# A change to a kernel

A Trainium2 kernel in raw Bass. Each change is traced through the code before it is run; then its result is given, and at the end why.

## The inputs

From the reference program:

~~~python
kernel_name = 'mk_gnn_resnorm_d2_gnn_r32_75f28a'
~~~

The reference program's inputs, by name, type and shape:

~~~text
x: float32 [3125, 128]
src: int32 [100000]
dst: int32 [100000]
edge_type_16: int32 [100000]
edge_weight: float32 [100000]
L0_gnn_W: float32 [128, 128]
L0_gnn_b: float32 [128]
L0_gnn_gamma: float32 [128]
L0_gnn_beta: float32 [128]
L1_gnn_W_rel: float32 [3, 16, 128, 128]
L1_gnn_b_rel: float32 [3, 128]
L1_gnn_W_loop: float32 [3, 128, 128]
L1_gnn_W_gat: float32 [3, 128, 128]
L1_gnn_attn_l: float32 [3, 4, 32]
L1_gnn_attn_r: float32 [3, 4, 32]
L1_gnn_b_gat: float32 [3, 128]
L1_gnn_W_fuse: float32 [256, 128]
L1_gnn_b_fuse: float32 [128]
L1_gnn_W_gate: float32 [129, 128]
L1_gnn_b_gate: float32 [128]
~~~

## The kernel

This version passes the check below. Parts that the changes do not touch are left out, as marked.

~~~python
import numpy as np
import concourse.bass as bass
from concourse import mybir
from contextlib import ExitStack
F32 = mybir.dt.float32
I32 = mybir.dt.int32
BF16 = mybir.dt.bfloat16
F16 = mybir.dt.float16
ALU = mybir.AluOpType
ACT = mybir.ActivationFunctionType
AX = mybir.AxisListType.X
D = 128
N = 3125
E = 100000
R = 16
H = 4
DH = D // H
L = 3
P = 125
TILES = E // P
KT = 4
PASSES = TILES // KT
NP = 5
TS = NP * KT
RING = (0, 1, 2, 0, 1)
SUPERS = PASSES // NP
W = 20
RC = R * W
HC = H * W
CH = 500
CHUNKS = -(-N // CH)
NPAD = CHUNKS * CH
CT = CH // P
PARTS = 3
SPLIT = D + H
ROW = SPLIT + PARTS * D // 2
SR = 100
SC = E // SR
SK = SC // P
HK = SK // 2
NR = -(-N // W)
FAR = 1.0e30
NONE = -1.0e28
WIDE = 60.0
WEIGHT_LOADS = 12 + 2 * L
EPS = 1e-5
SLOPE = 0.2
def spread(ap, dim, n):
    ap = ap.unsqueeze(dim)
    shape = list(ap.shape)
    shape[dim] = n
    return ap.broadcast_to(shape)
def build(nc, x, src, dst, etype, eweight, w0, b0, gamma, beta, wrel, brel, wloop, wgat,
          attnl, attnr, bgat, wfuse, bfuse, wgate, bgate, out, tables, x1_dram, most_dram):
    ctx = ExitStack()
    with ctx:
        def sb(name, shape, dt=F32):
            return ctx.enter_context(nc.sbuf_tensor(name, shape, dt))
        def psum(name, shape):
            return ctx.enter_context(nc.psum_tensor(name, shape, F32))
        def sem(name):
            return ctx.enter_context(nc.semaphore(name))
# ... lines 63 to 77 left out
        BREL, BGAT = 8, 8 + L
# ... lines 79 to 83 left out
        src_t = sb("src_t", [P, TILES], I32)
        gmin0 = sb("gmin0", [P, PASSES])
        gbase = sb("gbase", [P, PASSES])
        base_i = sb("base_i", [P, SUPERS, 8], I32)
        rounds_f = sb("rounds_f", [P, 2])
        rounds_i = sb("rounds_i", [P, 1], I32)
# ... lines 90 to 112 left out
        att_flat = att[:, :, :, :, :].rearrange("p a t h w -> p (a t h w)")
        gspan, base_f = att_flat[:, 0:PASSES], att_flat[:, PASSES:2 * PASSES]
        score_f = score.rearrange("p t h w -> p t (h w)")
        mwin = sb("mwin", [P, 2, H, W])
        small = sb("small", [128, 160])
        mwin_f = mwin[:, :, :, :].rearrange("p a h w -> p a (h w)")
        el_wide = small[:, 110:111].bitcast(I32)
        head_of, win_of = small[0:HC, 40:40 + H], small[0:HC, 50:50 + W]
        most_col, most_rhs = small[0:HC, 100:101], small[0:HC, 75:75 + W]
        most_el = acc[0:H, 0, :]
        hstage = sb("hstage", [128, CH])
# ... lines 124 to 130 left out
        bank = [psum(f"bank{i}", [128, 512]) for i in range(8)]
        s = {}
        def S(name):
            if name not in s:
                s[name] = sem(name)
            return s[name]
        edges_loaded, weights_loaded = S("edges_loaded"), S("weights_loaded")
        wrel_loaded, x_loaded, table_written = S("wrel_loaded"), S("x_loaded"), S("table_written")
        gathered = [sem(f"gathered{i}") for i in range(NP)]
        block = ctx.enter_context(nc.Block())
        seq = lambda a: a.rearrange("(p n) -> p n", p=SR)
        col = lambda a: a.rearrange("(d a) -> d a", a=1)
        @block.sync
        def _(sp):
            for i, a in enumerate((dst, etype, src)):
                sp.dma_start(seq_i[i], seq(a)).then_inc(edges_loaded, 16)
            ld_w = [(w0t[:, :], w0), (wfuse_sb[:, :, :], wfuse.rearrange("(a d) o -> d a o", a=2)),
                    (wgate_sb[:, :], wgate[0:D, :]),
                    (wloop_sb[:, :, :], wloop.rearrange("l d o -> d l o")),
# ... lines 150 to 168 left out
            sp.wait_ge(S("x_transposed"), N // P)
            sp.sem_inc(S("tab_free"), 1)
            sp.wait_ge(S("rounds_set"), 1)
            rounds = sp.value_load(rounds_i[0:1, 0:1], min_val=1, max_val=NR)
            wide = sp.alloc_register("wide")
            sp_bases = [sp.alloc_register(f"window{i}") for i in range(NP)]
            for l in range(L):
# ... lines 176 to 178 left out
                for c in range(CHUNKS):
# ... lines 180 to 182 left out
                    sp.wait_ge(table_written, 16 * (l * CHUNKS + c + 1))
                    sp.sem_inc(S("tab_free"), 1)
                if l == 0:
                    sp.dma_start(x1_dram, h_t[:, :]).then_inc(S("x1_saved"), 16)
                sp.wait_ge(S("el_wide_set"), l + 1)
                sp.nop(nofuse=True)
                sp.load(wide, el_wide[0:1, :])
                with sp.If_eq(wide, 1):
                    sp.wait_ge(S(f"most_ready{l}"), 1)
                    sp.dma_start(most_dram, most_el).then_inc(S(f"most_saved{l}"), 16)
                    sp.wait_ge(S(f"most_saved{l}"), 16)
                    sp.nop(nofuse=True)
                    with sp.Fori(0, rounds) as j:
                        sp.wait_ge(S(f"bases_set{l}"), j + 1)
                        sp.nop(nofuse=True)
                        with sp.Fori(0, SUPERS) as sp_no:
                            sp.load(sp_bases, base_i[0:1, bass.ds(sp_no, 1), 0:NP])
                            for i in range(NP):
                                at = sp.snap(sp_bases[i], min_val=0, max_val=N)
                                sp.wait_ge(S(f"window_used{l}"), (j * SUPERS + sp_no) * NP + i)
                                sp.nop(nofuse=True)
                                sp.dma_start(mwin[:, 0, :, :],
                                             most_dram[:, bass.ds(at, W)].unsqueeze(0).broadcast_to([P, H, W])
                                             ).then_inc(S(f"window_loaded{l}"), 16)
            sp.wait_ge(S("x1_saved"), 16)
            sp.wait_ge(S("sums_ready"), L + 1)
            sp.dma_start(er_b[:, 0, :], x1_dram).then_inc(S("x1_back"), 16)
            for c in range(CHUNKS):
                tiles = min(CT, N // P - c * CT)
# ... lines 212 to 214 left out
                sp.wait_ge(S("out_written"), 16 * (c + 1))
                sp.sem_inc(S("tab_free"), 1)
        @block.gpsimd
        def _(pool):
            nc.gpsimd.iota(iota_i, [[1, RC]], base=0, channel_multiplier=0).then_inc(S("iotas"), 1)
            nc.gpsimd.iota(pidx_i[:, :], [[0, 1]], base=0, channel_multiplier=1).then_inc(S("iotas"), 1)
            nc.gpsimd.memset(ones[:, :], 1.0).then_inc(S("ones_set"), 1)
            nc.gpsimd.memset(mean_w[:, :], 1.0 / D).then_inc(S("ones_set"), 1)
            nc.gpsimd.memset(eps[:, :], EPS).then_inc(S("passes_done"), NP)
            pool.wait_ge(S("rounds_set"), 1)
            wide = pool.alloc_register("wide")
            rounds = pool.value_load(rounds_i[0:1, 0:1], min_val=1, max_val=NR)
            pool.wait_ge(S("edges_tiled"), 6)
            for stage_no in range(L + 1):
                l = stage_no - 1
                table = x if stage_no == 0 else tables[l]
                width = D if stage_no == 0 else ROW
                if stage_no:
                    pool.wait_ge(table_written, 16 * CHUNKS * stage_no)
                    pool.wait_ge(S("el_wide_set"), stage_no)
                    pool.nop(nofuse=True)
                    pool.load(wide, el_wide[0:1, :])
                    with pool.If_eq(wide, 1):
                        with pool.Fori(0, rounds) as j:
                            with pool.Fori(0, PASSES) as g:
                                pool.wait_ge(S(f"most_cols{l}"), j * PASSES + g)
                                nc.gpsimd.tensor_copy(idx[:, 0:KT], src_t[:, bass.ds(g * KT, KT)]
                                                      ).then_inc(S(f"most_idx{l}"), 1)
                                pool.wait_ge(S(f"most_idx{l}"), j * PASSES + (g + 1))
                                pool.nop(nofuse=True)
                                for t in range(KT):
                                    pool.indirect_dma_start(
                                        rows[:, t, 0:width], None, table[:, :],
                                        bass.IndirectOffsetOnAxis(ap=idx[:, t:t + 1], axis=0)
                                    ).then_inc(S(f"most_gathered{l}"), 16)
                with pool.Fori(0, rounds) as j:
                    with pool.Fori(0, SUPERS) as sp_no:
                        q = pool.snap((rounds * stage_no + j) * SUPERS + sp_no)
                        for i in range(NP):
                            t0 = i * KT
                            pool.wait_ge(S("passes_done"), q * NP + (i + 1))
                            nc.gpsimd.tensor_copy(idx[:, t0:t0 + KT],
                                                  src_t[:, bass.ds(sp_no * TS + t0, KT)]).then_inc(S("idx_set"), 1)
                            pool.wait_ge(S("idx_set"), q * NP + (i + 1))
                            pool.nop(nofuse=True)
                            for t in range(t0, t0 + KT):
                                pool.indirect_dma_start(
                                    rows[:, t, 0:width], None, table[:, :],
                                    bass.IndirectOffsetOnAxis(ap=idx[:, t:t + 1], axis=0)
                                ).then_inc(gathered[i], 16)
        @block.tensor
        def _(pe):
            def mm(o, a, b, start=True, stop=True):
                return nc.tensor.matmul(o, a, b, start=start, stop=stop)
            pe.wait_ge(S("ident_set"), 1)
            for a in range(3):
                pe.wait_ge(S("edges_float"), a + 1)
                for half in range(2):
                    if a:
                        pe.wait_ge(S("edges_tiled"), 2 * (a - 1) + half + 1)
# ... lines 275 to 287 left out
            pe.wait_ge(S("weight_rows"), 1)
            mm(bank[4][:, 0:1], ones[0:SR, :], small[0:SR, 8:9]).then_inc(S("weight_total"), 1)
            for n in range(N // P):
                pe.wait_ge(S(f"x_loaded{n % 2}"), 16 * (n // 2 + 1))
# ... lines 292 to 296 left out
            wide = pe.alloc_register("wide")
            rounds = pe.value_load(rounds_i[0:1, 0:1], min_val=1, max_val=NR)
            def norm(i):
                pe.wait_ge(S("norm_in"), i + 1)
                mm(bank[2][:, 0:CH], mean_w[:, :], stage[0]).then_inc(S("norm_mean"), 1)
                pe.wait_ge(S("norm_square"), i + 1)
                mm(bank[3][:, 0:CH], mean_w[:, :], stage[2]).then_inc(S("norm_var"), 1)
            def new_table(c, l):
# ... lines 305 to 316 left out
                pe.wait_ge(S("table_rows"), l * CHUNKS + c + 1)
                pe.nop(nofuse=True)
            def project(stage_no, qa):
                pe.wait_ge(S("agg_kept"), qa * NP + 2 * stage_no)
                pe.wait_ge(S("part_ready"), qa + stage_no)
                for r in range(R):
                    mm(bank[4][:, 0:NP * W], wrel_sb[:, r, :], agg[:, :, r * W:(r + 1) * W],
                       r == 0, r == R - 1)
                for h in range(H):
                    m = mm(bank[5][h * DH:(h + 1) * DH, 0:NP * W],
                           wgat_sb[:, stage_no - 1, h * DH:(h + 1) * DH],
                           agg[:, :, RC + h * W:RC + (h + 1) * W])
                m.then_inc(S("projected"), 1)
            for stage_no in range(L + 1):
                if stage_no:
                    pe.wait_ge(wrel_loaded, 16 * stage_no)
                    pe.wait_ge(S("el_max"), stage_no)
                    nc.tensor.transpose(bank[5][0:2 * H, 0:P], small[0:P, 0:2 * H], ident[0:P, 0:P]
                                        ).then_inc(S("el_max_t"), 1)
                    pe.wait_ge(S("el_diag"), stage_no)
                    mm(bank[6][0:P, 0:2 * H], ones[0:2 * H, 0:P], small[0:2 * H, 20:20 + 2 * H]
                       ).then_inc(S("el_max_b"), 1)
                    pe.wait_ge(S("el_wide_set"), stage_no)
                    pe.nop(nofuse=True)
                    pe.load(wide, el_wide[0:1, :])
                    l = stage_no - 1
                    with pe.If_eq(wide, 1):
                        with pe.Fori(0, rounds) as j:
                            with pe.Fori(0, PASSES) as g:
                                pe.wait_ge(S(f"most_cols{l}"), j * PASSES + (g + 1))
                                nc.tensor.transpose(bank[7][0:HC, 0:P], mwin_f[:, 0, :], ident[0:P, 0:P]
                                                    ).then_inc(S(f"most_turned{l}"), 1)
                                pe.wait_ge(S(f"most_spread{l}"), j * PASSES + (g + 1))
                                mm(bank[6][0:H, 0:W], head_of, most_rhs).then_inc(S(f"most_heads{l}"), 1)
                    pe.wait_ge(S("zeros_set"), stage_no)
                    for k in (RING[3], RING[4], 3):
                        m = mm(bank[k][:, 0:RC + HC], ones[:, :], agg_flat[:, 0:RC + HC])
                    m.then_inc(S("banks_zeroed"), 1)
                with pe.Fori(0, rounds) as j:
                    with pe.Fori(0, SUPERS) as sp_no:
                        q = pe.snap((rounds * stage_no + j) * SUPERS + sp_no)
                        if stage_no == 0:
                            pe.wait_ge(S("hits_set"), q + 1)
                            pe.wait_ge(S("sum_kept"), q + 1)
                            for i in range(NP):
                                pe.wait_ge(gathered[i], (q + 1) * (16 * KT))
                                for t in range(KT):
                                    m = mm(bank[0][:, i * W:(i + 1) * W], rows[:, i * KT + t, 0:D],
                                           far[:, i * KT + t, :], t == 0, t == KT - 1)
                                m.then_inc(S("passes_done"), 1)
                        else:
                            qa = pe.snap((rounds * (stage_no - 1) + j) * SUPERS + sp_no)
                            for i in range(NP):
                                pe.wait_ge(gathered[i], (q + 1) * (16 * KT))
                                pe.wait_ge(S("onehots"), qa * NP + (i + 1))
                                pe.wait_ge(S("agg_kept"), qa * NP + (2 * (stage_no - 1) + (1, 2, 2, 3, 4)[i]))
                                for t in range(KT):
                                    for k in range(PARTS):
                                        c0 = 2 * SPLIT + k * D
                                        mm(bank[RING[i]][:, 0:RC], rows_b[:, i * KT + t, c0:c0 + D],
                                           rel[:, RING[i], t, :], t == 0 and k == 0, t == KT - 1 and k == PARTS - 1)
                                pe.wait_ge(S("weights_set"), qa * NP + (i + 2))
                                for t in range(KT):
                                    mm(bank[RING[i]][:, RC:RC + HC], rows[:, i * KT + t, 0:D],
# ... lines 381 to 383 left out
                                for t in range(KT):
                                    m = mm(bank[3][:, i * HC:(i + 1) * HC], ones[0:P, :],
                                           wts[:, RING[i], t, :], t == 0, t == KT - 1)
                                m.then_inc(S("passes_done"), 1)
                                if i == 0:
                                    project(stage_no, qa)
                if stage_no:
                    project(stage_no, pe.snap(rounds * (SUPERS * stage_no)))
                if stage_no == 0:
                    with pe.Fori(0, CHUNKS) as c:
# ... lines 394 to 397 left out
                        new_table(c, 0)
                else:
                    l = stage_no - 1
                    fb = l * CHUNKS
                    with pe.Fori(0, CHUNKS) as c:
# ... lines 403 to 405 left out
                        pe.wait_ge(S("branches"), c + (fb + 1))
                        mm(bank[1][:, 0:CH], wfuse_sb[:, 0, :], stage[0], True, False)
                        mm(bank[1][:, 0:CH], wfuse_sb[:, 1, :], stage[1], False, True).then_inc(S("fused"), 1)
                        if l == 0:
                            pe.wait_ge(S("gate_in"), c + 1)
                            mm(bank[2][:, 0:CH], wgate_sb[:, :], stage[2]).then_inc(S("gated"), 1)
                        if l < L - 1:
                            new_table(c, l + 1)
                        else:
                            norm(c + 2 * CHUNKS)
                            pe.wait_ge(S("final_ready"), c + 1)
# ... lines 417 to 420 left out
                            pe.wait_ge(S("final_kept"), c + 1)
                            pe.nop(nofuse=True)
        @block.vector
        def _(dve):
            v = nc.vector
            def linker(name, base=0):
                n = [0]
                def link(ins):
                    n[0] += 1
                    ins.then_inc(S(name), 1)
                    dve.wait_ge(S(name), base + n[0])
                return link
# ... lines 433 to 448 left out
            two = seq_f[0].rearrange("p (a n) -> p a n", a=2)
            v.tensor_reduce(small[0:SR, 0:2], two, AX, ALU.min)
            link(v.tensor_reduce(small[0:SR, 2:4], two, AX, ALU.max))
            link(v.tensor_tensor(small[0:SR, 4:6], small[0:SR, 2:4], small[0:SR, 0:2], ALU.subtract))
            scale = [1.0, float(W), 1.0]
            dsts = [dst_t, ety_t, src_t]
# ... lines 455 to 462 left out
            for k, c in enumerate((0, 1, 4, 5)):
                v.tensor_scalar(seq_f[2][:, k * SR:(k + 1) * SR], ident[0:SR, 0:SR], small[0:SR, c:c + 1], None,
                                ALU.mult).then_inc(S("span_diag"), 1)
            dve.wait_ge(S("spans_spread"), 1)
# ... lines 467 to 477 left out
            link(v.tensor_copy(w0t[:, :], bank[3][:, 0:D]))
            v.tensor_reduce(small[0:SR, 8:9], er_flat[0:SR, NPAD + 6 * SC:NPAD + 7 * SC], AX, ALU.add
                            ).then_inc(S("weight_rows"), 1)
            dve.wait_ge(S("weight_total"), 1)
# ... lines 482 to 493 left out
            wide = dve.alloc_register("wide")
            rounds = dve.value_load(rounds_i[0:1, 0:1], min_val=1, max_val=NR)
            def norm(i):
                dve.wait_ge(S("norm_mean"), i + 1)
                v.tensor_tensor(stage[1], stage[0], bank[2][:, 0:CH], ALU.subtract).then_inc(S("norm_centred"), 1)
                dve.wait_ge(S("norm_deviation"), i + 1)
                v.reciprocal(stage[4], stage[4]).then_inc(S("norm_reciprocal"), 1)
                dve.wait_ge(S("norm_reciprocal"), i + 1)
            def new_table(c, k0):
# ... lines 503 to 515 left out
                dve.wait_ge(S("er_kept"), (c + (k0 + 1)) * H)
                dve.nop(nofuse=True)
            for n, name in enumerate(("part_kept", "sum_kept", "part_ready", "weights_set")):
                v.memset(small[0:1, 120 + n:121 + n], 0.0).then_inc(S(name), 1)
            def add_part(n3, addr, name, base, done):
                lk = linker(name, base)
                for i in range(NP):
                    a = acc[:, 0:n3, bass.ds(addr[i], W)]
                    ins = v.tensor_tensor(a, a, part[:, 0:n3, i * W:(i + 1) * W], ALU.add)
                    if i < NP - 1:
                        lk(ins)
                ins.then_inc(S(done), 1)
            cur = [dve.alloc_register(f"base{i}") for i in range(NP)]
            prev = [dve.alloc_register(f"prev{i}") for i in range(NP)]
            def values(regs):
                return [dve.snap(r_, min_val=0, max_val=N) for r_ in regs]
            def start_round(name, j, keyed):
                nk = 7 if keyed else 3
                lk = linker(name, j * (nk + 1))
                lk(v.tensor_scalar(base_f, gbase[:, :], float(N), None, ALU.min))
                lk(v.tensor_copy(base_i[:, :, 0:NP], base_f.rearrange("p (s a) -> p s a", a=NP)))
                lk(v.tensor_tensor(ld[:, :].rearrange("p (a b) -> p a b", b=KT),
                                   dst_t[:, :].rearrange("p (a b) -> p a b", b=KT),
                                   spread(gbase[:, :], 2, KT), ALU.subtract))
                if keyed:
                    lk(v.tensor_scalar(relkey[:, :], ld[:, :], -(W - 1) / 2.0, None, ALU.add))
                    lk(v.tensor_tensor(relkey[:, :], relkey[:, :], relkey[:, :], ALU.mult))
                    lk(v.tensor_scalar(relkey[:, :], relkey[:, :], (W / 2.0) ** 2, 1.0e5, ALU.is_gt, ALU.mult))
                    lk(v.tensor_tensor(relkey[:, :], relkey[:, :], ld[:, :], ALU.add))
                    v.tensor_tensor(relkey[:, :], relkey[:, :], ety_t[:, :], ALU.add)
                dve.nop(nofuse=True)
            def end_round(name, j, keyed):
                nk = 7 if keyed else 3
                v.tensor_scalar(gbase[:, :], gbase[:, :], float(W), None, ALU.add).then_inc(S(name), 1)
                dve.wait_ge(S(name), j * (nk + 1) + (nk + 1))
                dve.nop(nofuse=True)
            def find_most(l):
                lk = linker(f"most_start{l}")
                lk(v.tensor_reduce(head_of, ident[0:HC, 0:HC].rearrange("p (h w) -> p h w", w=W), AX, ALU.add))
                lk(v.tensor_reduce(win_of, ident[0:HC, 0:HC].rearrange("p (h w) -> p w h", w=W), AX, ALU.add))
                lk(v.memset(most_el, -FAR))
                lk(v.tensor_copy(gbase[:, :], gmin0[:, :]))
                with dve.Fori(0, rounds) as j:
                    start_round(f"most_round{l}", j, False)
                    with dve.Fori(0, SUPERS) as sp_no:
                        ql = dve.snap(j * SUPERS + sp_no)
                        dve.load(cur, base_i[0:1, bass.ds(sp_no, 1), 0:NP])
                        bases = values(cur)
                        lk = linker(f"most_steps{l}", ql * (2 + 2 * NP))
                        lk(v.tensor_tensor(far[:, :, :], spread(iota[0:P, 0:W], 1, TS),
                                           spread(ld[:, bass.ds(sp_no * TS, TS)], 2, W), ALU.not_equal))
                        lk(v.tensor_scalar(far[:, :, :], far[:, :, :], -FAR, None, ALU.mult))
                        for i in range(NP):
                            n = dve.snap(ql * NP + i)
                            dve.wait_ge(S(f"most_gathered{l}"), (n + 1) * (16 * KT))
                            lk(v.tensor_tensor(raw, spread(far[:, i * KT:(i + 1) * KT, :], 2, H),
                                               spread(rows[:, 0:KT, D:D + H], 3, W), ALU.add))
                            v.tensor_reduce(mwin_f[:, 0, :], raw_f.rearrange("p t c -> p c t"), AX, ALU.max
                                            ).then_inc(S(f"most_cols{l}"), 1)
                            dve.wait_ge(S(f"most_turned{l}"), n + 1)
                            lk(v.tensor_reduce(most_col, bank[7][0:HC, 0:P], AX, ALU.max))
                            v.tensor_scalar(most_rhs, win_of, most_col, None, ALU.mult
                                            ).then_inc(S(f"most_spread{l}"), 1)
                            dve.wait_ge(S(f"most_heads{l}"), n + 1)
                            a = acc[0:H, 0, bass.ds(bases[i], W)]
                            v.tensor_tensor(a, a, bank[6][0:H, 0:W], ALU.max).then_inc(S(f"most_kept{l}"), 1)
                            dve.wait_ge(S(f"most_kept{l}"), n + 1)
                        dve.nop(nofuse=True)
                    end_round(f"most_round{l}", j, False)
                v.tensor_scalar(most_el, most_el, NONE, None, ALU.max).then_inc(S(f"most_ready{l}"), 1)
                dve.wait_ge(S(f"most_saved{l}"), 16)
                lk = linker(f"most_end{l}")
                lk(v.memset(most_el, 0.0))
            def sweep(stage_no, exact):
                l = stage_no - 1
                lk = linker("sweep_start", stage_no)
                lk(v.tensor_copy(gbase[:, :], gmin0[:, :]))
                with dve.Fori(0, rounds) as j:
                    jl = dve.snap(rounds * l + j) if stage_no else j
                    start_round("rounds_layer" if stage_no else "rounds_first", jl, stage_no > 0)
                    if exact:
                        v.memset(small[0:1, 130:131], 0.0).then_inc(S(f"bases_set{l}"), 1)
                    with dve.Fori(0, SUPERS) as sp_no:
                        q = dve.snap((rounds * stage_no + j) * SUPERS + sp_no)
                        ql = dve.snap(j * SUPERS + sp_no)
                        dve.load(cur, base_i[0:1, bass.ds(sp_no, 1), 0:NP])
                        bases = values(cur)
                        ld_s = spread(ld[:, bass.ds(sp_no * TS, TS)], 2, W)
                        cols_w = spread(iota[0:P, 0:W], 1, TS)
                        if stage_no == 0:
                            dve.wait_ge(S("passes_done"), (q + 1) * NP)
                            v.tensor_tensor(far[:, :, :], cols_w, ld_s, ALU.is_equal
                                            ).then_inc(S("hits_set"), 1)
                            dve.wait_ge(S("sum_ready"), q + 1)
                            add_part(1, bases, "added0", ql * (NP - 1), "sum_kept")
                        else:
                            qa = dve.snap((rounds * l + j) * SUPERS + sp_no)
                            lk = linker("far_steps", qa * 2)
                            lk(v.tensor_tensor(far[:, :, :], cols_w, ld_s, ALU.not_equal))
                            lk(v.tensor_scalar(far[:, :, :], far[:, :, :], -FAR, None, ALU.mult))
                            for i in range(NP):
                                g0 = i * KT
                                lk = linker("score_steps", (qa * NP + i) * 3)
                                er_w = er_b[0:P, :, bass.ds(bases[i], W)]
                                dve.wait_ge(gathered[i], (q + 1) * (16 * KT))
                                v.tensor_tensor(raw, spread(far[:, g0:g0 + KT, :], 2, H),
                                                spread(rows[:, g0:g0 + KT, D:D + H], 3, W), ALU.add)
                                most = mwin[:, 0, :, :] if exact else spread(gmx[:, :], 2, W)
                                if exact:
                                    dve.wait_ge(S(f"window_loaded{l}"), ((ql * NP) + (i + 1)) * 16)
                                lk(v.tensor_tensor(mwin[:, 0, :, :], er_w, most, ALU.add))
                                v.tensor_tensor(raw, raw, spread(er_w, 1, KT), ALU.add)
                                lk(v.scalar_tensor_tensor(out=mwin[:, 1, :, :], in0=mwin[:, 0, :, :], scalar=SLOPE,
                                                          in1=mwin[:, 0, :, :], op0=ALU.mult, op1=ALU.max))
                                if exact:
                                    v.memset(small[0:1, 131:132], 0.0).then_inc(S(f"window_used{l}"), 1)
                                dve.wait_ge(S("weights_set"), qa * NP + (i + 1))
                                lk(v.scalar_tensor_tensor(out=score_f, in0=raw_f, scalar=SLOPE, in1=raw_f,
                                                          op0=ALU.mult, op1=ALU.max))
                                v.tensor_tensor(score_f, score_f,
                                                spread(mwin[:, 1, :, :].rearrange("p h w -> p (h w)"), 1, KT),
                                                ALU.subtract).then_inc(S("scores_set"), 1)
                                dve.wait_ge(S("passes_done"), q * NP + (4, 5, 5, 6, 7)[i])
                                for t in range(KT):
                                    ins = v.tensor_scalar(rel[:, RING[i], t, :], iota16[:, :],
                                                          relkey[:, bass.ds(sp_no * TS + (g0 + t), 1)], None,
                                                          ALU.is_equal)
                                ins.then_inc(S("onehots"), 1)
# ... lines 644 to 647 left out
                            for a, b in zip(prev, bases):
                                dve.reg_mov(a, b)
                    end_round("rounds_layer" if stage_no else "rounds_first", jl, stage_no > 0)
            for stage_no in range(L + 1):
                l = stage_no - 1
                if stage_no:
                    lk = linker("largest_el", (stage_no - 1) * 6)
                    dve.wait_ge(S("el_kept"), CHUNKS * stage_no)
                    els = el_all[:, 0:N // P, :].rearrange("p n h -> p h n")
                    v.tensor_reduce(small[0:P, 0:H], els, AX, ALU.max)
                    lk(v.tensor_reduce(small[0:P, 8:8 + H], els, AX, ALU.min))
                    v.tensor_scalar(small[0:P, H:2 * H], small[0:P, 8:8 + H], -1.0, None, ALU.mult
                                    ).then_inc(S("el_max"), 1)
                    v.memset(agg_flat[:, :], 0.0).then_inc(S("zeros_set"), 1)
                    dve.wait_ge(S("el_max_t"), stage_no)
                    lk(v.tensor_reduce(small[0:2 * H, 16:17], bank[5][0:2 * H, 0:P], AX, ALU.max))
                    v.tensor_scalar(small[0:2 * H, 20:20 + 2 * H], ident[0:2 * H, 0:2 * H], small[0:2 * H, 16:17],
                                    None, ALU.mult).then_inc(S("el_diag"), 1)
                    dve.wait_ge(S("el_max_b"), stage_no)
                    lk(v.tensor_copy(gmx[:, :], bank[6][0:P, 0:H]))
                    lk(v.tensor_tensor(small[0:P, 30:30 + H], gmx[:, :], bank[6][0:P, H:2 * H], ALU.add))
                    lk(v.tensor_reduce(small[0:P, 35:36], small[0:P, 30:30 + H], AX, ALU.max))
                    v.tensor_scalar(el_wide[0:P, :], small[0:P, 35:36], WIDE, None, ALU.is_gt
                                    ).then_inc(S("el_wide_set"), 1)
                    lk(v.memset(acc[:, :, :], 0.0))
                    dve.wait_ge(S("el_wide_set"), stage_no)
                    dve.nop(nofuse=True)
                    for r_ in prev:
                        dve.reg_mov(r_, 0)
# ... lines 677 to 679 left out
                if stage_no:
                    with dve.If_eq(wide, 1):
                        sweep(stage_no, True)
                    with dve.Else():
                        sweep(stage_no, False)
                else:
                    sweep(0, False)
                if stage_no:
                    qe = dve.snap(rounds * (SUPERS * stage_no))
                    addr = values(prev)
                    dve.wait_ge(S("part_ready"), qe + (stage_no + 1))
# ... lines 691 to 694 left out
                if stage_no == 0:
                    with dve.Fori(0, CHUNKS) as c:
# ... lines 697 to 709 left out
                        new_table(c, 0)
                else:
                    fb = l * CHUNKS
                    if l == 0:
                        dve.wait_ge(S("x1_saved"), 16)
                    with dve.Fori(0, CHUNKS) as c:
# ... lines 716 to 724 left out
                        if l == 0:
# ... lines 726 to 731 left out
                            dve.wait_ge(S("h_stage"), c + (CHUNKS + 1))
                        else:
                            dve.wait_ge(S("relu_done"), c + ((l - 1) * CHUNKS + 1))
                        if l < L - 1:
                            new_table(c, (l + 1) * CHUNKS)
                        else:
                            dve.wait_ge(S("x1_back"), 16)
                            v.tensor_tensor(stage[0], hstage[:, :], er_b[:, 0, cc], ALU.add).then_inc(S("norm_in"), 1)
                            norm(c + 2 * CHUNKS)
                            v.tensor_tensor(hstage[:, :], stage[1], stage[4], ALU.mult).then_inc(S("final_ready"), 1)
                            dve.wait_ge(S("final_kept"), c + 1)
                            dve.nop(nofuse=True)
        @block.scalar
        def _(act):
            a_ = nc.scalar
            act.wait_ge(S("rounds_set"), 1)
            rounds = act.value_load(rounds_i[0:1, 0:1], min_val=1, max_val=NR)
            act.wait_ge(S("passes_done"), NP)
            def norm(i):
                act.wait_ge(S("norm_centred"), i + 1)
                a_.activation(stage[2], stage[1], ACT.Square).then_inc(S("norm_square"), 1)
                act.wait_ge(S("norm_var"), i + 1)
                a_.activation(stage[4], bank[3][:, 0:CH], ACT.Sqrt, bias=eps[:, 0:1]).then_inc(S("norm_deviation"), 1)
# ... lines 755 to 768 left out
            def keep_agg(i, q):
                act.wait_ge(S("passes_done"), q * NP + (i + (NP + 1)))
                a_.activation(agg[:, i, :], bank[RING[i]][:, 0:RC + HC], ACT.Copy).then_inc(S("agg_kept"), 1)
            def keep_den(qa, stage_no):
                act.wait_ge(S("part_kept"), qa + stage_no)
                for h in range(H):
                    den = bank[3][h * DH:(h + 1) * DH, 0:NP * HC].rearrange("p (i g w) -> p i g w", g=H, w=W)
                    ins = a_.activation(part[h * DH:(h + 1) * DH, 2, :].rearrange("p (i w) -> p i w", w=W),
                                        den[:, :, h, :], ACT.Copy)
                ins.then_inc(S("den_kept"), 1)
            def keep_part(qa, stage_no):
                act.wait_ge(S("projected"), qa + stage_no)
                a_.activation(part[:, 0, :], bank[4][:, 0:NP * W], ACT.Copy)
                a_.activation(part[:, 1, :], bank[5][:, 0:NP * W], ACT.Copy).then_inc(S("part_ready"), 1)
            for stage_no in range(L + 1):
                if stage_no:
                    a_.activation(small[:, 150:151], eps[:, 0:1], ACT.Exp)
                    act.wait_ge(S("banks_zeroed"), stage_no)
                with act.Fori(0, rounds) as j:
                    with act.Fori(0, SUPERS) as sp_no:
                        q = act.snap((rounds * stage_no + j) * SUPERS + sp_no)
                        if stage_no == 0:
                            act.wait_ge(S("passes_done"), (q + 2) * NP)
                            a_.activation(part[:, 0, :], bank[0][:, 0:NP * W], ACT.Copy).then_inc(S("sum_ready"), 1)
                        else:
                            qa = act.snap((rounds * (stage_no - 1) + j) * SUPERS + sp_no)
                            def exponent(i):
                                act.wait_ge(S("scores_set"), qa * NP + (i + 1))
                                a_.activation(wts[:, RING[i], :, :], score_f, ACT.Exp
                                              ).then_inc(S("weights_set"), 1)
                            keep_agg(3, q - 1)
                            exponent(0)
# ... lines 801 to 844 left out
NAMES = ["x", "src", "dst", "edge_type_16", "edge_weight", "L0_gnn_W", "L0_gnn_b", "L0_gnn_gamma", "L0_gnn_beta",
         "L1_gnn_W_rel", "L1_gnn_b_rel", "L1_gnn_W_loop", "L1_gnn_W_gat", "L1_gnn_attn_l", "L1_gnn_attn_r",
         "L1_gnn_b_gat", "L1_gnn_W_fuse", "L1_gnn_b_fuse", "L1_gnn_W_gate", "L1_gnn_b_gate"]
def kernel(**inputs):
# ... lines 849 to 852 left out
    for name in NAMES:
        a = np.ascontiguousarray(inputs[name])
        arrays[f"in_{name}"] = a
        args.append(nc.dram_tensor(f"in_{name}", a.shape, mybir.dt.from_np(a.dtype), kind="ExternalInput").ap())
    out = nc.dram_tensor("out_x", (N, D), F32, kind="ExternalOutput").ap()
    tables = [nc.dram_tensor(f"table{l}", (NPAD, ROW), F32, kind="Internal").ap() for l in range(L)]
    x1_dram = nc.dram_tensor("x1_t", (D, NPAD), F32, kind="Internal").ap()
    most_dram = nc.dram_tensor("most_el", (H, NPAD), F32, kind="Internal").ap()
# ... lines 861 to 863 left out
~~~

## The check

Each version is built for the chip and then run in the instruction-level simulator with its race detector on. The run must end, and the outputs must be finite and agree with the reference within bounds. A version can fail by a data race, a semaphore race, a deadlock, NaN or inf, wrong values, a read of memory that it has not written, or a refusal by the build. The simulator fills memory that was never written with NaN and refuses most reads of bytes that still belong to an earlier tile.

## Change 1, to the kernel above

~~~diff
--- before.py
+++ after.py
@@ -137,6 +137,8 @@
         edges_loaded, weights_loaded = S("edges_loaded"), S("weights_loaded")
         wrel_loaded, x_loaded, table_written = S("wrel_loaded"), S("x_loaded"), S("table_written")
         gathered = [sem(f"gathered{i}") for i in range(NP)]
+        gather_sems = range(gathered[0].num, gathered[0].num + NP)
+        assert [g.num for g in gathered] == list(gather_sems)
         block = ctx.enter_context(nc.Block())
         seq = lambda a: a.rearrange("(p n) -> p n", p=SR)
         col = lambda a: a.rearrange("(d a) -> d a", a=1)
@@ -199,7 +201,7 @@
                             sp.load(sp_bases, base_i[0:1, bass.ds(sp_no, 1), 0:NP])
                             for i in range(NP):
                                 at = sp.snap(sp_bases[i], min_val=0, max_val=N)
-                                sp.wait_ge(S(f"window_used{l}"), (j * SUPERS + sp_no) * NP + i)
+                                sp.wait_ge(S(f"window_used{l}"), (j * SUPERS + sp_no) * NP + (i + 1))
                                 sp.nop(nofuse=True)
                                 sp.dma_start(mwin[:, 0, :, :],
                                              most_dram[:, bass.ds(at, W)].unsqueeze(0).broadcast_to([P, H, W])
@@ -225,6 +227,12 @@
             wide = pool.alloc_register("wide")
             rounds = pool.value_load(rounds_i[0:1, 0:1], min_val=1, max_val=NR)
             pool.wait_ge(S("edges_tiled"), 6)
+            pool.sem_inc(S("restarted"), 1)
+            def restart(done):
+                pool.nop(nofuse=True)
+                pool.dma_reset(gather_sems)
+                pool.sem_clear(gather_sems)
+                pool.sem_inc(S(done), 1)
             for stage_no in range(L + 1):
                 l = stage_no - 1
                 table = x if stage_no == 0 else tables[l]
@@ -235,9 +243,10 @@
                     pool.nop(nofuse=True)
                     pool.load(wide, el_wide[0:1, :])
                     with pool.If_eq(wide, 1):
+                        pool.sem_inc(S(f"most_restarted{l}"), 1)
                         with pool.Fori(0, rounds) as j:
                             with pool.Fori(0, PASSES) as g:
-                                pool.wait_ge(S(f"most_cols{l}"), j * PASSES + g)
+                                pool.wait_ge(S(f"most_cols{l}"), j * PASSES + (g + 1))
                                 nc.gpsimd.tensor_copy(idx[:, 0:KT], src_t[:, bass.ds(g * KT, KT)]
                                                       ).then_inc(S(f"most_idx{l}"), 1)
                                 pool.wait_ge(S(f"most_idx{l}"), j * PASSES + (g + 1))
@@ -246,7 +255,9 @@
                                     pool.indirect_dma_start(
                                         rows[:, t, 0:width], None, table[:, :],
                                         bass.IndirectOffsetOnAxis(ap=idx[:, t:t + 1], axis=0)
-                                    ).then_inc(S(f"most_gathered{l}"), 16)
+                                    ).then_inc(gathered[0], 16)
+                            pool.wait_ge(S(f"most_cols{l}"), (j + 1) * PASSES + 1)
+                            restart(f"most_restarted{l}")
                 with pool.Fori(0, rounds) as j:
                     with pool.Fori(0, SUPERS) as sp_no:
                         q = pool.snap((rounds * stage_no + j) * SUPERS + sp_no)
@@ -262,6 +273,10 @@
                                     rows[:, t, 0:width], None, table[:, :],
                                     bass.IndirectOffsetOnAxis(ap=idx[:, t:t + 1], axis=0)
                                 ).then_inc(gathered[i], 16)
+                    pool.wait_ge(S("passes_done"), ((rounds * stage_no + j) * SUPERS + (SUPERS + 1)) * NP)
+                    if stage_no:
+                        pool.wait_ge(S("scores_set"), ((rounds * l + j) * SUPERS + SUPERS) * NP)
+                    restart("restarted")
         @block.tensor
         def _(pe):
             def mm(o, a, b, start=True, stop=True):
@@ -343,23 +358,27 @@
                     with pe.If_eq(wide, 1):
                         with pe.Fori(0, rounds) as j:
                             with pe.Fori(0, PASSES) as g:
-                                pe.wait_ge(S(f"most_cols{l}"), j * PASSES + (g + 1))
+                                pe.wait_ge(S(f"most_cols{l}"), j * PASSES + (g + 2))
                                 nc.tensor.transpose(bank[7][0:HC, 0:P], mwin_f[:, 0, :], ident[0:P, 0:P]
                                                     ).then_inc(S(f"most_turned{l}"), 1)
                                 pe.wait_ge(S(f"most_spread{l}"), j * PASSES + (g + 1))
                                 mm(bank[6][0:H, 0:W], head_of, most_rhs).then_inc(S(f"most_heads{l}"), 1)
+                        pe.wait_ge(S(f"most_restarted{l}"), rounds + 1)
+                        pe.nop(nofuse=True)
                     pe.wait_ge(S("zeros_set"), stage_no)
                     for k in (RING[3], RING[4], 3):
                         m = mm(bank[k][:, 0:RC + HC], ones[:, :], agg_flat[:, 0:RC + HC])
                     m.then_inc(S("banks_zeroed"), 1)
                 with pe.Fori(0, rounds) as j:
+                    pe.wait_ge(S("restarted"), j + (1 if stage_no == 0 else rounds * stage_no + 1))
+                    pe.nop(nofuse=True)
                     with pe.Fori(0, SUPERS) as sp_no:
                         q = pe.snap((rounds * stage_no + j) * SUPERS + sp_no)
                         if stage_no == 0:
                             pe.wait_ge(S("hits_set"), q + 1)
                             pe.wait_ge(S("sum_kept"), q + 1)
                             for i in range(NP):
-                                pe.wait_ge(gathered[i], (q + 1) * (16 * KT))
+                                pe.wait_ge(gathered[i], (sp_no + 1) * (16 * KT))
                                 for t in range(KT):
                                     m = mm(bank[0][:, i * W:(i + 1) * W], rows[:, i * KT + t, 0:D],
                                            far[:, i * KT + t, :], t == 0, t == KT - 1)
@@ -367,7 +386,7 @@
                         else:
                             qa = pe.snap((rounds * (stage_no - 1) + j) * SUPERS + sp_no)
                             for i in range(NP):
-                                pe.wait_ge(gathered[i], (q + 1) * (16 * KT))
+                                pe.wait_ge(gathered[i], (sp_no + 1) * (16 * KT))
                                 pe.wait_ge(S("onehots"), qa * NP + (i + 1))
                                 pe.wait_ge(S("agg_kept"), qa * NP + (2 * (stage_no - 1) + (1, 2, 2, 3, 4)[i]))
                                 for t in range(KT):
@@ -532,6 +551,8 @@
             def start_round(name, j, keyed):
                 nk = 7 if keyed else 3
                 lk = linker(name, j * (nk + 1))
+                if keyed:
+                    dve.wait_ge(S("weights_set"), j * PASSES + 1)
                 lk(v.tensor_scalar(base_f, gbase[:, :], float(N), None, ALU.min))
                 lk(v.tensor_copy(base_i[:, :, 0:NP], base_f.rearrange("p (s a) -> p s a", a=NP)))
                 lk(v.tensor_tensor(ld[:, :].rearrange("p (a b) -> p a b", b=KT),
@@ -553,12 +574,15 @@
                 lk = linker(f"most_start{l}")
                 lk(v.tensor_reduce(head_of, ident[0:HC, 0:HC].rearrange("p (h w) -> p h w", w=W), AX, ALU.add))
                 lk(v.tensor_reduce(win_of, ident[0:HC, 0:HC].rearrange("p (h w) -> p w h", w=W), AX, ALU.add))
+                v.memset(mwin_f[0:1, 0, 0:1], 0.0).then_inc(S(f"most_cols{l}"), 1)
                 lk(v.memset(most_el, -FAR))
                 lk(v.tensor_copy(gbase[:, :], gmin0[:, :]))
                 with dve.Fori(0, rounds) as j:
                     start_round(f"most_round{l}", j, False)
                     with dve.Fori(0, SUPERS) as sp_no:
                         ql = dve.snap(j * SUPERS + sp_no)
+                        dve.wait_ge(S(f"most_restarted{l}"), j + 1)
+                        dve.nop(nofuse=True)
                         dve.load(cur, base_i[0:1, bass.ds(sp_no, 1), 0:NP])
                         bases = values(cur)
                         lk = linker(f"most_steps{l}", ql * (2 + 2 * NP))
@@ -567,7 +591,7 @@
                         lk(v.tensor_scalar(far[:, :, :], far[:, :, :], -FAR, None, ALU.mult))
                         for i in range(NP):
                             n = dve.snap(ql * NP + i)
-                            dve.wait_ge(S(f"most_gathered{l}"), (n + 1) * (16 * KT))
+                            dve.wait_ge(gathered[0], (sp_no * NP + (i + 1)) * (16 * KT))
                             lk(v.tensor_tensor(raw, spread(far[:, i * KT:(i + 1) * KT, :], 2, H),
                                                spread(rows[:, 0:KT, D:D + H], 3, W), ALU.add))
                             v.tensor_reduce(mwin_f[:, 0, :], raw_f.rearrange("p t c -> p c t"), AX, ALU.max
@@ -584,6 +608,8 @@
                     end_round(f"most_round{l}", j, False)
                 v.tensor_scalar(most_el, most_el, NONE, None, ALU.max).then_inc(S(f"most_ready{l}"), 1)
                 dve.wait_ge(S(f"most_saved{l}"), 16)
+                dve.wait_ge(S(f"most_restarted{l}"), rounds + 1)
+                v.memset(small[0:1, 131:132], 0.0).then_inc(S(f"window_used{l}"), 1)
                 lk = linker(f"most_end{l}")
                 lk(v.memset(most_el, 0.0))
             def sweep(stage_no, exact):
@@ -595,6 +621,8 @@
                     start_round("rounds_layer" if stage_no else "rounds_first", jl, stage_no > 0)
                     if exact:
                         v.memset(small[0:1, 130:131], 0.0).then_inc(S(f"bases_set{l}"), 1)
+                    dve.wait_ge(S("restarted"), j + (1 if stage_no == 0 else rounds * stage_no + 1))
+                    dve.nop(nofuse=True)
                     with dve.Fori(0, SUPERS) as sp_no:
                         q = dve.snap((rounds * stage_no + j) * SUPERS + sp_no)
                         ql = dve.snap(j * SUPERS + sp_no)
@@ -617,7 +645,7 @@
                                 g0 = i * KT
                                 lk = linker("score_steps", (qa * NP + i) * 3)
                                 er_w = er_b[0:P, :, bass.ds(bases[i], W)]
-                                dve.wait_ge(gathered[i], (q + 1) * (16 * KT))
+                                dve.wait_ge(gathered[i], (sp_no + 1) * (16 * KT))
                                 v.tensor_tensor(raw, spread(far[:, g0:g0 + KT, :], 2, H),
                                                 spread(rows[:, g0:g0 + KT, D:D + H], 3, W), ALU.add)
                                 most = mwin[:, 0, :, :] if exact else spread(gmx[:, :], 2, W)
~~~

### Trace

1. The hunks, in order.
 - `gather_sems`, plus an assert that the five `gathered` numbers are consecutive.
 - SP: the `window_used{l}` threshold rises from `+ i` to `+ (i + 1)`.
 - Pool: one `sem_inc` of new `restarted`, and `restart(done)`, made of nop, `dma_reset`, `sem_clear` and `sem_inc`.
 - Pool wide branch: one `most_restarted{l}` increment, `most_cols` threshold +1, gathers count on `gathered[0]` instead of `most_gathered{l}`, and each round ends in a wait and a restart.
 - Pool sweep: waits on `passes_done` and `scores_set`, then a restart, per round.
 - PE: `most_cols` threshold `g + 2`, a wait for `most_restarted{l}`, a wait for `restarted` per round, and gather thresholds in `sp_no` instead of `q`.
 - DVE: a `weights_set` wait in `start_round`, a one-element memset of `mwin` that increments `most_cols`, waits for `most_restarted{l}` and `restarted`, gather thresholds in `sp_no`, and an extra `window_used` increment.

2. Constants: TILES = 800, PASSES = 200, SUPERS = 40, NP = 5, KT = 4, so one pass adds 64 to a gather semaphore. In a sweep round each `gathered[i]` climbs to 40·64 = 2560. Within one round a wait of `(sp_no + 1) * 64` gives 64 at sp_no 0, 1280 at 19 and 2560 at 39. These agree with the increments if every round starts at zero.

3. Does the clear come after every waiter, in stage 0? The only printed waiter is PE. Its last wait, for 2560 on `gathered[4]`, is followed by matmuls, and the last of them increments `passes_done`. That semaphore starts at NP = 5 from the `eps` memset. After round 0 it is 5 + 200 = 205, and Pool waits for (0·40 + 41)·5 = 205. For round j the wait is (40j + 41)·5, again the full count. All five semaphores have been awaited at their full value by then, so no increment is in flight at the clear. DVE does not wait on `gathered` in stage 0.

4. Can a waiter of the next round see an old value? After round 0 PE would meet `gathered[0] >= 64` with 2560 still standing. `pe.wait_ge(S("restarted"), j + 1)` stops that: the count is 1 from the start and 2 after round 0's clear, while PE in round 1 wants 2. For stage s, round j, PE wants rounds·s + j + 1, which is the initial 1 plus every earlier round. The DVE line is the same. All `restarted` increments come from Pool, after its clear in program order.

5. In stages 1 to 3 there are two waiters. DVE waits on `gathered[i]` and later in that pass increments `scores_set`; Pool waits for ((rounds·l + j)·40 + 40)·5, so 200 in the first round of stage 1. `scores_set` has no initial increment and gains 5 per super, so the count fits. PE is covered by `passes_done` as in step 3. Part of PE's and the sweep's inner loop is left out; no unseen waiter is assumed.

6. Does the restart make a cycle? In the last super of a round PE needs `onehots` 200, `weights_set` qa·5 + 6 (initial 1 plus five exponents) and `agg_kept`. DVE supplies the onehots before it ends the round, and ACT the exponents. The project of the last super comes in the next round's `if i == 0`, or after the loops, not before the final `passes_done`. Nothing that Pool awaits comes from DVE after its `restarted` wait. There is no cycle in the printed lines; ACT's inner order is partly left out.

7. New wait in `start_round`: `weights_set >= j * PASSES + 1`, with j = jl = rounds·l + j. At jl = 0 this is 1, from the initial memset. At jl = 1 it is 201, the initial one plus the 200 exponents of the round before, whose scores DVE has already issued. ACT's last exponent does not print any need for the next round. It is met.

8. Wide branch, `most_cols`. The initial memset gives 1. Pool at j = 0, g = 0 waits for 1, at g = 1 for 2, after the first reduce. PE at g = 0 waits for 2, the first reduce, and so cannot transpose after the memset alone. The round's end waits for 201, that is 1 + 200. In round 1, g = 0, Pool wants 201, which stands. PE in round 1, g = 0 wants 202. All thresholds shift by exactly the one added increment.

9. Wide branch, the gather counts. DVE waits for `(sp_no * NP + (i + 1)) * 64`: 64 first, 6400 at sp_no 19, i 4, and 12800 last. Pool issues four gathers of 16 per pass on `gathered[0]`, 200 passes: 12800. DVE's reduce after the last wait raises `most_cols` to 201, which Pool awaits before the clear. Next round DVE wants `most_restarted{l}` 2: 1 at entry plus one clear. At entry, is `gathered[0]` zero? Pool raised the entry count after the previous stage's restart, in its own order. It holds.

10. From wide branch to sweep: `restarted` alone already has rounds·stage + 1, so it would let PE pass before the last wide clear. PE therefore waits for `most_restarted{l} >= rounds + 1` inside its If, and DVE does the same at the end of `find_most`. Pool produces 1 + rounds. The count is reached without help from PE beyond the wide loop, and PE's and DVE's wide loops do not wait on it at that value earlier.

11. Window counts. `window_used{l}` now starts at 1, set after `most_saved` and the last restart. SP's first wait is 1 and the nth (from 0) is n + 1, met when n windows have been consumed. The initial memset does not depend on SP beyond `most_saved`, which SP has issued before. No circular wait.

12. Does the new memset of `mwin_f[0:1, 0, 0:1]` race? It writes partition 0 of `mwin`. Former users are DVE, the SP window DMAs, awaited through `window_loaded`, and PE's transposes, awaited through `most_turned`. The next writer is the first reduce, after several linked DVE steps. The VectorE queue is strict FIFO, and the awaited later steps, `lk(v.memset(most_el, -FAR))` among them, stand between. The same dependence on a later link carries `raw` in the sweep. The value is overwritten before PE reads.

13. Do `rows` and `idx` gain hazards? Wide gathers write `rows[:, 0:4]` after Pool has waited on the previous round's `passes_done` and `scores_set`; the sweep's first gathers follow the final `most_cols` wait. Both are more tightly ordered than before.

14. Build: semaphores change by +1 (`restarted`) and three for three (`most_restarted` for `most_gathered`). The assert holds if consecutive allocations are consecutive numbers, as five calls in one list suggest. The Trainium skill does not say what `dma_reset` demands; at that point no gather is outstanding.

15. Weighing: no miscount, no open clear and no cycle was found. The riskiest access is the clear of `gather_sems` against PE's and DVE's waits, closed by the `passes_done`, `scores_set` and `most_cols` waits before it and by `restarted` and `most_restarted` after it. What remains is the builder's handling of `dma_reset` and the unseen lines. The forecast is a pass.

Verdict before the run: it passes the check (chance of passing: 82 in 100).

### Result

The version passed the check.

## Why change 1 passed

A near version failed with a semaphore race:

~~~text
SemaphoreRace: PE (I-7319) waits for semaphore $105 gathered0 >= 64 but is not ordered after Pool (I-677) (cleared it to 0), which can make it false again: on hardware the wait may pass before that, after it, or never.
~~~

From that version to this one (the hunks that bear on the fault; 3 others are left out):

~~~diff
--- before.py
+++ after.py
@@ -228,9 +228,10 @@
             rounds = pool.value_load(rounds_i[0:1, 0:1], min_val=1, max_val=NR)
             pool.wait_ge(S("edges_tiled"), 6)
-            def restart():
+            pool.sem_inc(S("restarted"), 1)
+            def restart(done):
                 pool.nop(nofuse=True)
                 pool.dma_reset(gather_sems)
                 pool.sem_clear(gather_sems)
-                pool.sem_inc(S("restarted"), 1)
+                pool.sem_inc(S(done), 1)
             for stage_no in range(L + 1):
                 l = stage_no - 1
@@ -243,7 +244,8 @@
                     pool.load(wide, el_wide[0:1, :])
                     with pool.If_eq(wide, 1):
+                        pool.sem_inc(S(f"most_restarted{l}"), 1)
                         with pool.Fori(0, rounds) as j:
                             with pool.Fori(0, PASSES) as g:
-                                pool.wait_ge(S(f"most_cols{l}"), j * PASSES + g)
+                                pool.wait_ge(S(f"most_cols{l}"), j * PASSES + (g + 1))
                                 nc.gpsimd.tensor_copy(idx[:, 0:KT], src_t[:, bass.ds(g * KT, KT)]
                                                       ).then_inc(S(f"most_idx{l}"), 1)
@@ -255,6 +257,6 @@
                                         bass.IndirectOffsetOnAxis(ap=idx[:, t:t + 1], axis=0)
                                     ).then_inc(gathered[0], 16)
-                            pool.wait_ge(S(f"most_cols{l}"), (j + 1) * PASSES)
-                            restart()
+                            pool.wait_ge(S(f"most_cols{l}"), (j + 1) * PASSES + 1)
+                            restart(f"most_restarted{l}")
                 with pool.Fori(0, rounds) as j:
                     with pool.Fori(0, SUPERS) as sp_no:
@@ -275,5 +277,5 @@
                     if stage_no:
                         pool.wait_ge(S("scores_set"), ((rounds * l + j) * SUPERS + SUPERS) * NP)
-                    restart()
+                    restart("restarted")
         @block.tensor
         def _(pe):
@@ -357,9 +359,11 @@
                         with pe.Fori(0, rounds) as j:
                             with pe.Fori(0, PASSES) as g:
-                                pe.wait_ge(S(f"most_cols{l}"), j * PASSES + (g + 1))
+                                pe.wait_ge(S(f"most_cols{l}"), j * PASSES + (g + 2))
                                 nc.tensor.transpose(bank[7][0:HC, 0:P], mwin_f[:, 0, :], ident[0:P, 0:P]
                                                     ).then_inc(S(f"most_turned{l}"), 1)
                                 pe.wait_ge(S(f"most_spread{l}"), j * PASSES + (g + 1))
                                 mm(bank[6][0:H, 0:W], head_of, most_rhs).then_inc(S(f"most_heads{l}"), 1)
+                        pe.wait_ge(S(f"most_restarted{l}"), rounds + 1)
+                        pe.nop(nofuse=True)
                     pe.wait_ge(S("zeros_set"), stage_no)
                     for k in (RING[3], RING[4], 3):
@@ -367,4 +371,6 @@
                     m.then_inc(S("banks_zeroed"), 1)
                 with pe.Fori(0, rounds) as j:
+                    pe.wait_ge(S("restarted"), j + (1 if stage_no == 0 else rounds * stage_no + 1))
+                    pe.nop(nofuse=True)
                     with pe.Fori(0, SUPERS) as sp_no:
                         q = pe.snap((rounds * stage_no + j) * SUPERS + sp_no)
@@ -573,4 +582,6 @@
                     with dve.Fori(0, SUPERS) as sp_no:
                         ql = dve.snap(j * SUPERS + sp_no)
+                        dve.wait_ge(S(f"most_restarted{l}"), j + 1)
+                        dve.nop(nofuse=True)
                         dve.load(cur, base_i[0:1, bass.ds(sp_no, 1), 0:NP])
                         bases = values(cur)
@@ -598,4 +609,6 @@
                 v.tensor_scalar(most_el, most_el, NONE, None, ALU.max).then_inc(S(f"most_ready{l}"), 1)
                 dve.wait_ge(S(f"most_saved{l}"), 16)
+                dve.wait_ge(S(f"most_restarted{l}"), rounds + 1)
+                v.memset(small[0:1, 131:132], 0.0).then_inc(S(f"window_used{l}"), 1)
                 lk = linker(f"most_end{l}")
                 lk(v.memset(most_el, 0.0))
@@ -609,4 +622,6 @@
                     if exact:
                         v.memset(small[0:1, 130:131], 0.0).then_inc(S(f"bases_set{l}"), 1)
+                    dve.wait_ge(S("restarted"), j + (1 if stage_no == 0 else rounds * stage_no + 1))
+                    dve.nop(nofuse=True)
                     with dve.Fori(0, SUPERS) as sp_no:
                         q = dve.snap((rounds * stage_no + j) * SUPERS + sp_no)
~~~

The easiest place to break is PE's first gather wait of a round, `pe.wait_ge(gathered[i], (sp_no + 1) * (16 * KT))`, which is 64 at sp_no 0. A finished sweep round leaves 40·64 = 2560 standing until Pool's `pool.sem_clear(gather_sems)`, so that wait could pass on the old count.

The line that keeps it right is `pe.wait_ge(S("restarted"), j + (1 if stage_no == 0 else rounds * stage_no + 1))`, met, from the second sweep round on, only after Pool's clear of the sweep round before.

The near version shows what that line prevents. Its `restart()` already incremented `restarted` after the clear, but the diff adds the only printed waits for it, and its PE had none. The message names PE's wait for `gathered0 >= 64` as not ordered after Pool's clear (I-677). It does not say which clear that is; it may be a sweep round's or one of the wide branch's, since those passes also count on `gathered[0]`. The change covers both: wide rounds get their own `most_restarted{l}`, and PE waits for `rounds + 1` of it, so a wide clear no longer counts as a sweep restart.

The rule behind the message: a wait must be ordered after a clear that can make it false again, or the clear after the wait. In the other direction, `passes_done`, `scores_set` and `most_cols` hold the clear until the waiters have passed.

On a chip. No chip run of this version is shown, and a pass in the simulator leaves that open.

The trace in hindsight. Step 4 decided it, with step 10 for the wide branch.

- Step 4: "All `restarted` increments come from Pool, after its clear" is false for the first, which precedes any clear.
- Step 6: "Nothing that Pool awaits comes from DVE after its `restarted` wait" is too broad: within a round DVE raises `scores_set`, which Pool awaits, and the onehots behind `passes_done` after its `restarted` wait. That wait needs only earlier restarts, and nothing Pool awaits comes after DVE's wait for the coming restart, so no cycle follows.
- Step 13: "the previous round's `passes_done` and `scores_set`" is false before stage 1, where `if stage_no:` skips `scores_set`, and between wide rounds, where `most_cols` is awaited.

Steps 6 and 7 leaned on left-out ACT lines, step 14 on a guess about `dma_reset` and consecutive numbers. The pass settles these for the simulator.

To carry over. When a semaphore is cleared and counted again each round, check that every engine waiting on it first waits for a signal raised after the clear, here with a separate signal for the wide rounds.
